# A change to a kernel

A Trainium2 kernel in raw Bass. Each change is traced through the code before it is run; then its result is given, and at the end why.

## The inputs

The reference program's inputs, by name, type and shape:

~~~text
x: float32 [3125, 128]
src: int32 [100000]
dst: int32 [100000]
edge_type_8: int32 [100000]
edge_weight1: float32 [100000, 1]
L0_gnn_W1l: float32 [128, 128]
L0_gnn_b1: float32 [128]
L0_gnn_W1r: float32 [128, 128]
L0_gnn_W2l: float32 [128, 128]
L0_gnn_b2: float32 [128]
L0_gnn_W2r: float32 [128, 128]
L1_gnn_q_w0: float32 [128, 128]
L1_gnn_q_b0: float32 [128]
L1_gnn_k_w0: float32 [128, 128]
L1_gnn_k_b0: float32 [128]
L1_gnn_v_w0: float32 [128, 128]
L1_gnn_v_b0: float32 [128]
L1_gnn_s_w0: float32 [128, 128]
L1_gnn_s_b0: float32 [128]
L1_gnn_q_w1: float32 [128, 128]
L1_gnn_q_b1: float32 [128]
L1_gnn_k_w1: float32 [128, 128]
L1_gnn_k_b1: float32 [128]
L1_gnn_v_w1: float32 [128, 128]
L1_gnn_v_b1: float32 [128]
L1_gnn_s_w1: float32 [128, 128]
L1_gnn_s_b1: float32 [128]
L2_gnn_Wq: float32 [128, 128]
L2_gnn_bq: float32 [128]
L2_gnn_Wk: float32 [128, 128]
L2_gnn_bk: float32 [128]
L2_gnn_Wv: float32 [128, 128]
L2_gnn_bv: float32 [128]
L2_gnn_Wo: float32 [128, 128]
L2_gnn_bo: float32 [128]
L2_gnn_edge_bias: float32 [8, 8]
L2_gnn_W1: float32 [128, 128]
L2_gnn_b1: float32 [128]
L2_gnn_W2: float32 [128, 128]
L2_gnn_b2: float32 [128]
L2_gnn_g1: float32 [128]
L2_gnn_be1: float32 [128]
L2_gnn_g2: float32 [128]
L2_gnn_be2: float32 [128]
L3_gnn_W1: float32 [128, 128]
L3_gnn_b1: float32 [128]
L3_gnn_W2: float32 [128, 128]
L3_gnn_b2: float32 [128]
~~~

## The kernel

This version passes the check below. Parts that the changes do not touch are left out, as marked.

~~~python
from contextlib import ExitStack
import concourse.bass as bass
from concourse import mybir
F32 = mybir.dt.float32
BF16 = mybir.dt.bfloat16
F8 = mybir.dt.float8e4
I32 = mybir.dt.int32
U8 = mybir.dt.uint8
ALU = mybir.AluOpType
ACT = mybir.ActivationFunctionType
AX = mybir.AxisListType
P = 128
N = 3125
E = 100000
D = 128
HEADS = 8
CH = D // HEADS
TYPES = 8
NB = 25
NX = N // NB
NP = P
NODES = NP * NB
EVEN = 112
GROUP = 14
GROUPS = 56
RING = 3
OUT = 2
LOOPS = GROUPS // RING
# ... lines 29 to 34 stand in the diff
REST = E - FULL * STEPS
LO = 64
HI = NODES // LO
AW = D + 2 * HEADS
PER_BANK = 4
BLOCKS = [(b, min(b + PER_BANK, NB)) for b in range(0, NB, PER_BANK)]
NBLK = len(BLOCKS)
QBUF = 3
# ... lines 43 to 47 left out
SUM, ATT, MAX = "sum", "att", "max"
KINDS = [SUM, SUM, ATT, ATT, ATT, MAX, MAX]
PASSES = len(KINDS)
# ... lines 51 to 62 left out
def in_stages(phase, after=0):
# ... lines 64 to 68 left out
def out_last(phase, after=0):
# ... lines 70 to 74 left out
def ordered(phase, order, after=0):
# ... lines 76 to 79 left out
def job_plan():
    plan, at, done, by_vector, taken = {}, 0, [], [], {False: 0, True: 0}
    for phase, stages in PHASES.items():
        for stage, b in in_stages(phase):
            for name in stages[stage]:
# ... lines 85 to 87 left out
                plan[name, b] = (at, n)
                for _ in range(n):
                    taken[on_vector] += 1
                    done.append(taken[on_vector])
                    by_vector.append(on_vector)
                at += n
    return plan, done, by_vector
def gnn_kernel(nc, A):
    JOB, TAKEN, BY_VECTOR = job_plan()
    MARK = {}
    NORM = {}
    def job_end(name, b):
        first, n = JOB[name, b]
        return TAKEN[first + n - 1]
    ctx = ExitStack()
    with ctx:
        def sb(name, shape, dt=F32):
            return ctx.enter_context(nc.sbuf_tensor(name, shape, dt))
        def sem(name):
            return ctx.enter_context(nc.semaphore(name))
# ... lines 108 to 114 stand in the diff
        sorted_edges = dram("sorted_edges", [EPAD, 4], I32)
# ... lines 116 to 124 stand in the diff
        out_att = outs[:, :].rearrange("p (s j w) -> p s j w", s=OUT, j=GROUP)
        work = sb("work", [P, 8192])
        XR = sb("XR", [P, NB, D])
        H = sb("H", [P, NB, D])
        KEEP = sb("KEEP", [P, NB * D])
        src_i = sb("src_i", [P, STEPS], I32)
        dst_i = sb("dst_i", [P, STEPS], I32)
        flags = sb("flags", [P, GROUPS, GROUP + 1])
        bias = sb("bias", [P, STEPS, HEADS])
        W = sb("W", [P, 20, D])
        brow3 = sb("brow3", [3, LINEAR, D], BF16)
        affine = sb("affine", [P, 4, D])
        ebias = sb("ebias", [P, TYPES, HEADS])
# ... lines 138 to 141 left out
        lo_iota_i = sb("lo_iota_i", [P, LO], I32)
        part_i = sb("part_i", [P, 1], I32)
        head_i = sb("head_i", [P, 1], I32)
        zero_bf = sb("zero_bf", [P, PAIR * LO], BF16)
        bias_row = sb("bias_row", [P, 4 * D])
        near_idx = sb("near_idx", [P, RING, 2, GROUP], I32)
        LO_AT = RING * GROUP * D
        HI_AT = LO_AT + GROUP * LO
        hot_lo = arena[:, LO_AT:HI_AT].bitcast(BF16).rearrange("p (b j n) -> p b j n", b=2, j=GROUP)
        hot_hi = arena[:, HI_AT:HI_AT + GROUP * HI].bitcast(BF16).rearrange("p (b j n) -> p b j n", b=2, j=GROUP)
        DECAY_AT, SUMS_AT = HI_AT + GROUP * HI, HI_AT + GROUP * HI + (GROUP + 1) * D
# ... lines 153 to 158 stand in the diff
        sort_below = sb("sort_below", [P, SEVERAL])
        row4 = sb("row4", [P, 4], I32)
        rank_one = sb("rank_one", [P, 1], I32)
        before = sb("before", [P, 1], I32)
        small = sb("small", [P, 16])
# ... lines 164 to 171 left out
        head_w = sb("head_w", [P, 3, HEADS])
# ... lines 173 to 176 left out
        info = sb("info", [P, 5, NB])
        last_i = sb("last_i", [P, NB], I32)
        bn_st = sb("bn_st", [P, NB, 6])
        mean_var = sb("mean_var", [P, NB, 2])
        var = sb("var", [P, NB])
        root = sb("root", [P, NB])
        rinv = sb("rinv", [P, NB])
        rden = sb("rden", [P, NB, HEADS])
        UA = sb("UA", [P, 2, 2, HEADS, GROUP + 1])
        MLS = sb("MLS", [P, RING, 2, HEADS, GROUP + 1])
        MS, LS = MLS[:, :, 0, :, :], MLS[:, :, 1, :, :]
        fences = sb("fences", [P, 2, HEADS, GROUP + 1])
        DE = sb("DE", [P, 2, 2, HEADS, GROUP])
        LD = sb("LD", [P, 2, HEADS, GROUP + 1])
        last_rows = arena[0:NP, 0:NB * AW]
        kvq = arena[0:NP, NB * AW:NB * AW + QBUF * PER_BANK * 3 * D].rearrange(
            "p (s i f) -> p s i f", s=QBUF, f=3 * D)
        T1 = outs[:, 0:NB * D].rearrange("p (i f) -> p i f", f=D)
        aT = work[:, 0:NODES]
        T2 = work[:, NB * D:2 * NB * D].rearrange("p (i f) -> p i f", f=D)
        KN = KEEP[:, :].rearrange("p (i f) -> p i f", f=D)
        def node_rows(k):
            w = AW if KINDS[k] == ATT else D
            return last_rows[:, 0:NB * w].rearrange("p (i f) -> p i f", f=w)
        dstf, bound, rank, column_no, later, equal = (work[:, i * STEPS:(i + 1) * STEPS] for i in range(6))
        rank_i = bound.bitcast(I32)
        column_no_i = later.bitcast(I32)
        part_less_i = rank[:, 0:P].bitcast(I32)
        below = arena[:, 0:SEVERAL * STEPS // 4].bitcast(U8).rearrange("p (a t) -> p a t", a=SEVERAL)
        other_i = arena[:, 7 * STEPS:8 * STEPS].bitcast(I32)
        other = arena[:, 8 * STEPS:9 * STEPS]
        edges_back = arena[:, 0:4 * STEPS].bitcast(I32).rearrange("p (t c) -> p t c", c=4)
        MORE_AT = NB * P + STEPS + GROUP * TYPES * (1 + HEADS)
        bias_flat = bias[:, :, :].rearrange("p t h -> p (t h)")
        brow = bias_flat[0:1, NB * P:NB * P + 17 * D].rearrange("p (i f) -> p i f", f=D)
        LOW_AT = NB * P + STEPS
        brow_low = work[0:1, LOW_AT:LOW_AT + LINEAR * D].bitcast(BF16).rearrange("p (a i f) -> p a i f", a=2, f=D)
        brow_rest = work[0:1, LOW_AT + LINEAR * D:LOW_AT + 2 * LINEAR * D].rearrange("p (i f) -> p i f", f=D)
        GD, GS = GROUP * D, (GROUP + 1) * D
        far_q = {k: (KEEP[:, 0:GD] if k == 4 else H[:, 0:GROUP, :].rearrange("p j f -> p (j f)"))
                 .rearrange("p (j f) -> p j f", j=GROUP) for k in range(PASSES) if KINDS[k] == ATT}
        dB = [work[:, b * GS:(b + 1) * GS] for b in range(2)]
        OS = [work[:, (2 + b) * GS:(3 + b) * GS] for b in range(2)]
        lohi = work[:, 0:2 * STEPS].rearrange("p (a t) -> p a t", a=2)
        lohi_i = work[:, 2 * STEPS:4 * STEPS].bitcast(I32).rearrange("p (a t) -> p a t", a=2)
        typef = work[:, NB * P:NB * P + STEPS]
        type_i = work[:, 6 * STEPS:7 * STEPS].bitcast(I32)
        hot_ty = work[:, NB * P + STEPS:NB * P + STEPS + GROUP * TYPES].rearrange("p (j k) -> p j k", k=TYPES)
        bias_k = work[:, NB * P + STEPS + GROUP * TYPES:MORE_AT].rearrange(
            "p (j h k) -> p j h k", k=TYPES, h=HEADS)
# ... lines 227 to 230 left out
        banks_ps = ctx.enter_context(nc.psum_tensor("banks_ps", [P, 4 * 512], F32))
        bank = [banks_ps[:, b * 512:(b + 1) * 512] for b in range(4)]
        pair_ps = ctx.enter_context(nc.psum_tensor("pair_ps", [P, 4 * 512], F32))
        hist_ps, flag_ps = pair_ps[:, 0:512], pair_ps[:, 512:1024]
        iota_ps = flag_ps[:, 384:384 + LO]
        ebias_ps = flag_ps[:, 448:448 + HEADS * TYPES].rearrange("p (h k) -> p h k", k=TYPES)
        cin_ps, cout_ps = pair_ps[:, 1024:1536], pair_ps[:, 1536:2048]
        msg = banks_ps[:, 0:GS]
        prod = pair_ps[:, 0:GD].rearrange("p (j f) -> p j f", j=GROUP)
        next_q = pair_ps[:, GD:GS]
        LA = banks_ps[:, GS:GS + HEADS * (GROUP + 1)].rearrange("p (h t) -> p h t", h=HEADS)
        s_x = [sem(f"x_loaded{b}") for b in range(NBLK)]
        s_spare = sem("spare_rows_filled")
        s_edges = sem("edges_loaded")
        s_weights = sem("weights_loaded")
        s_parts = sem("bias_parts_laid")
        s_const = sem("constants_made")
# ... lines 248 to 255 left out
        s_brow = sem("bias_rows_spread")
        s_root = sem("roots_taken")
        s_norm = sem("norm_scaled")
# ... lines 259 to 265 stand in the diff
        s_spilled = sem("unsorted_stored")
        s_other = sem("other_edges_loaded")
        s_rank = sem("rank_steps")
# ... lines 269 to 277 left out
        s_weigh = sem("weights_exped")
# ... lines 279 to 285 left out
        s_kvq = [sem(f"kvq_stored{i}") for i in range(QBUF)]
# ... lines 287 to 292 left out
        s_node = [sem(f"node_rows_landed{b}") for b in range(NBLK)]
        s_out = sem("output_stored")
        def uses(s, g=GROUPS):
# ... lines 296 to 303 stand in the diff
            return sum(KINDS[j] != ATT for j in range(k)) * GROUPS + g + 1
        def per_att(k, each):
            return sum(each(j) for j in range(k) if KINDS[j] == ATT) * GROUPS
        A_STEPS = {k: 6 + (k == 4) for k in range(PASSES)}
        B_STEPS = 3
        att_base = {k: per_att(k, lambda j: A_STEPS[j] + B_STEPS) for k in range(PASSES)}
        weigh_base = {k: per_att(k, lambda j: 3) for k in range(PASSES)}
        rows_base = {k: per_att(k, lambda j: 2) + scanned(k, -1) for k in range(PASSES)}
        far_base = {k: per_att(k, lambda j: 2) for k in range(PASSES)}
        def after_a(k, g, i):
            first = A_STEPS[k] * g + B_STEPS * (g - 1)
            if isinstance(g, int) and g == 0:
                first = 0
            return first + att_base[k] + i
        def after_b(k, g, i):
            na = GROUPS if isinstance(g, int) and g == GROUPS - 1 else g + 2
# ... lines 320 to 329 left out
        FIRST_BIAS = {2: "L1_gnn_k_b0", 3: "L1_gnn_k_b1", 4: "L2_gnn_bk"}
# ... lines 331 to 336 left out
            return k + 1
        def att_number(k):
            return [j for j in range(PASSES) if KINDS[j] == ATT].index(k)
# ... lines 340 to 346 stand in the diff
        def node_count(k, b):
            return 16 * (BLOCKS[b][1] - BLOCKS[b][0]) * (k + 1)
        def slot_out(k, g):
            return (out_att if KINDS[k] == ATT else out_plain)[:, g % OUT, :, :]
        block = ctx.enter_context(nc.Block())
        @block.vector
        def _(v):
            done = [0]
            def step(ins, mark=None):
                done[0] += 1
                ins.then_inc(s_vec, 1)
                v.wait_ge(s_vec, done[0])
                if mark:
                    MARK[mark] = done[0]
            def ready(semaphore, value):
                if not (isinstance(value, int) and value == 0):
# ... lines 363 to 365 left out
            def spread(a, b, last=D):
                b0, b1 = BLOCKS[b]
                return a[0:NP, b0:b1].unsqueeze(2).to_broadcast([NP, b1 - b0, last])
            roots = {}
            def moments(name, src, b):
                b0, b1 = BLOCKS[b]
                for i in range(b0, b1):
                    ins = v.bn_stats(bn_st[0:NP, i, :], src[0:NP, i, :])
                step(ins)
                for i in range(b0, b1):
                    ins = v.bn_aggr(mean_var[0:NP, i, :], bn_st[0:NP, i, :])
# ... lines 377 to 380 left out
            def rectified(src, dst, b):
                for i in range(*BLOCKS[b]):
                    ins = v.tensor_scalar(dst[0:NP, i, :], src[0:NP, i, :], mean_var[0:NP, i, 0:1], 0.0,
# ... lines 384 to 389 left out
            def mapped(name, src, dst, b, row, more, mark=None):
                for i in range(*BLOCKS[b]):
                    ins = v.scalar_tensor_tensor(src[0:NP, i, :], src[0:NP, i, :], mean_var[0:NP, i, 0:1],
# ... lines 393 to 395 left out
                for i in range(*BLOCKS[b]):
                    ins = v.scalar_tensor_tensor(dst[0:NP, i, :], src[0:NP, i, :], rinv[0:NP, i:i + 1], more(i),
                                                 ALU.mult, ALU.add)
                step(ins, mark)
            RANK_FIRST, RANK_EACH = 5, 2 + 3 * (STEPS // SEVERAL)
            def rank_edges():
                def counted(ins, n):
                    ins.then_inc(s_rank, 1)
# ... lines 404 to 409 left out
                with v.Fori(0, P) as j:
                    at = j * RANK_EACH + RANK_FIRST
# ... lines 412 to 423 left out
                first = RANK_FIRST + P * RANK_EACH
# ... lines 425 to 482 left out
            step(v.tensor_copy(small[:, 0:1], before[:, :]))
            step(v.tensor_tensor(small[:, 1:2], dstf[:, 0:1], small[:, 0:1], ALU.is_equal))
            step(v.tensor_tensor(small[:, 2:3], dstf[:, 0:1], dstf[:, STEPS - 1:STEPS], ALU.is_equal))
            step(v.tensor_tensor(small[:, 3:4], small[:, 1:2], small[:, 2:3], ALU.mult))
            step(v.tensor_copy(tails[:, 1, :], small[:, 1:2].to_broadcast([P, P])))
            step(v.tensor_copy(tails[:, 0, :], small[:, 3:4].to_broadcast([P, P])), "whole")
            step(v.tensor_tensor(typef, dstf, dstf[:, 0:1].to_broadcast([P, STEPS]), ALU.is_equal))
            step(v.tensor_reduce(small[:, 7:8], typef, AX.X, ALU.add))
            step(v.tensor_copy(small[:, 8:9], part_i[:, :]))
            step(v.tensor_tensor(head_i[:, :], small[:, 7:8], small[:, 8:9], ALU.add), "heads")
            step(v.tensor_single_scalar(lohi_i[:, 0, :], dst_i[:, :], LO - 1, ALU.bitwise_and))
            step(v.tensor_single_scalar(lohi_i[:, 1, :], dst_i[:, :], LO.bit_length() - 1, ALU.arith_shift_right))
            step(v.tensor_scalar(dst_i[:, :], dst_i[:, :], float(N - 1), None, ALU.min))
            step(v.tensor_copy(dstf, dst_i[:, :]))
            by_window = dstf.rearrange("p (g j) -> p g j", j=SPAN)
            ahead = work[:, 5 * STEPS:6 * STEPS].rearrange("p (g j) -> p g j", j=SPAN)
# ... lines 499 to 504 stand in the diff
            v.wait_ge(s_far, 1)
            step(v.tensor_copy(iota_ps, lo_iota[:, :]))
            def plain_group(k, g):
                ops = (ALU.mult, ALU.add) if KINDS[k] == SUM else (ALU.add, ALU.max)
# ... lines 509 to 516 left out
            def hots(g, part):
                b = g % 2
                first = g * GROUP
# ... lines 520 to 522 left out
                v.tensor_tensor(hot[:, b, :, :],
                                lohi[:, part, first:first + GROUP].unsqueeze(2).to_broadcast([P, GROUP, width]),
                                iota_ps[:, 0:width].unsqueeze(1).to_broadcast([P, GROUP, width]),
                                ALU.is_equal).then_inc(s_hot, 1)
            def edge_bias(g, part):
                first = g * GROUP
                g3 = g * 3
                ready(s_bias, g3 + part)
                if part == 0:
                    v.tensor_tensor(hot_ty[:, :, :],
                                    typef[:, first:first + GROUP].unsqueeze(2).to_broadcast([P, GROUP, TYPES]),
                                    iota_ps[:, 0:TYPES].unsqueeze(1).to_broadcast([P, GROUP, TYPES]),
                                    ALU.is_equal).then_inc(s_bias, 1)
                elif part == 1:
                    v.tensor_tensor(bias_k,
                                    hot_ty.unsqueeze(2).to_broadcast([P, GROUP, HEADS, TYPES]),
                                    ebias_ps.unsqueeze(1).to_broadcast([P, GROUP, HEADS, TYPES]),
                                    ALU.mult).then_inc(s_bias, 1)
                else:
                    v.tensor_reduce(bias[:, first:first + GROUP, :], bias_k, AX.X, ALU.add).then_inc(s_bias, 1)
            def part_a(k, g):
                s, b, first = g % RING, g % 2, g * GROUP
                n = 0
                def chain(ins):
                    nonlocal n
                    n += 1
                    ins.then_inc(s_att, 1)
                    v.wait_ge(s_att, after_a(k, g, n))
                wide = [P, GROUP, D]
# ... lines 552 to 557 stand in the diff
                chain(v.tensor_reduce(scores, prod.rearrange("p j (h c) -> p j h c", c=CH), AX.X, ALU.add))
                if k == 4:
                    chain(v.tensor_tensor(scores, scores, bias[:, first:first + GROUP, :], ALU.add))
                chain(v.tensor_tensor_scan(flat(MS[:, s, :, :]), flat(fences[:, b, :, :]), flat(UA[:, b, 1, :, :]), 0.0,
                                           ALU.add, ALU.max))
                chain(v.tensor_tensor(UA[:, b, 0, :, 1:GROUP + 1], MS[:, s, :, 0:GROUP],
                                      fences[:, b, :, 1:GROUP + 1], ALU.add))
                chain(v.tensor_tensor(DE[:, b, :, :, :], UA[:, b, :, :, 1:GROUP + 1],
# ... lines 566 to 571 stand in the diff
                s, b = g % RING, g % 2
                n = 0
                def chain(ins):
                    nonlocal n
                    n += 1
                    ins.then_inc(s_att, 1)
                    v.wait_ge(s_att, after_b(k, g, n))
                v.wait_ge(s_weigh, g * 3 + (weigh_base[k] + 3))
                v.wait_ge(s_on, g + (att_number(k) * GROUPS + 1))
                chain(v.tensor_tensor_scan(flat(LS[:, s, :, :]), flat(LD[:, b, :, :]), flat(LA), 0.0,
                                           ALU.mult, ALU.add))
                vals = ring[:, s, :, D:2 * D].rearrange("p j (h c) -> p j h c", c=CH)
                wts = LA[:, :, 1:GROUP + 1].rearrange("p h j -> p j h").unsqueeze(3).to_broadcast(
                    [P, GROUP, HEADS, CH])
                chain(v.tensor_tensor(by_edge(msg).rearrange("p j (h c) -> p j h c", c=CH), vals, wts,
                                      ALU.mult))
                if g >= 2:
                    v.wait_ge(s_rows, rows_base[k] + 2 * (g - 1))
                chain(v.tensor_tensor_scan(OS[b], dB[b], msg, 0.0, ALU.mult, ALU.add))
                assert n == B_STEPS
            def carry_scan(k):
                v.wait_ge(s_cin, cin_count(k))
                turned = cin_ps[:, 0:3 * P].rearrange("p (a q) -> p a q", a=3)
                if KINDS[k] == SUM:
                    step(v.tensor_tensor_scan(carT[:, 0, :], whole[:, :], turned[:, 0, :], 0.0, ALU.mult, ALU.add))
                elif KINDS[k] == MAX:
                    step(v.tensor_tensor_scan(carT[:, 0, :], fenceT[:, :], turned[:, 0, :], NEG, ALU.add, ALU.max))
                else:
# ... lines 600 to 603 left out
                    step(v.tensor_tensor(carE[:, 0, :], carE[:, 0, :], m, ALU.subtract))
                    step(v.tensor_tensor(carE[:, 1, :], turned[:, 1, :], m, ALU.subtract), f"carry_in{k}")
                    v.wait_ge(s_cexp, att_number(k) + 1)
# ... lines 607 to 615 left out
            def join_heads(k):
# ... lines 617 to 631 left out
                v.wait_ge(s_hexp, att_number(k) + 1)
# ... lines 633 to 657 left out
            def prepare_weights():
# ... lines 659 to 666 left out
                for i, part in enumerate(parts):
                    step(v.tensor_copy(part, rest), "biases")
                    if i < 2:
                        step(v.tensor_tensor(brow_rest, rest, part, ALU.subtract))
                        rest = brow_rest
            def run_pass(k):
                if KINDS[k] != ATT:
                    for g in range(GROUPS):
                        if k == 0 and g == GROUPS // 2:
                            finish_setup()
                        if k == 0 and g == GROUPS * 3 // 4:
                            prepare_weights()
# ... lines 679 to 684 stand in the diff
                            part_a(k, g + 1)
                        part_b(k, g)
                    b = (GROUPS - 1) % 2
                    step(v.tensor_copy(tails[:, 0, :], column(OS[b], GROUP)))
                    for i, a in ((1, MS), (2, LS)):
                        step(v.tensor_copy(tails[:, i, :].rearrange("p (h c) -> p h c", c=CH),
                                           a[:, (GROUPS - 1) % RING, :, GROUP].unsqueeze(2).to_broadcast([P, HEADS, CH])),
# ... lines 692 to 694 left out
            def degrees():
                v.wait_ge(s_hist, GROUPS + 2)
                step(v.tensor_copy(hist_pairs[:, :], hist_ps[0:PAIR * HI, 0:PAIR * LO]), "pairs")
                v.wait_ge(s_hist, GROUPS + 3)
# ... lines 699 to 703 left out
                step(v.tensor_copy(small[0:HI, 4:5], flag_ps[0:HI, 256:257]))
                step(v.tensor_scalar(end_sb[:, :], end_sb[:, :], small[0:HI, 4:5], None, ALU.add), "info")
# ... lines 706 to 714 left out
            def joined(k, b, name):
                v.wait_ge(s_node[b], node_count(k, b))
                rows3 = tiles(node_rows(k), b)
# ... lines 718 to 722 left out
            def attended(k, b, mark=None):
                b0, b1 = BLOCKS[b]
                v.wait_ge(s_node[b], node_count(k, b))
                rows3 = tiles(node_rows(k), b)
# ... lines 727 to 735 left out
            def projected(k, name, b, n_w):
                b0, b1 = BLOCKS[b]
                used = kvq_count(k, b) - 16 * kvq_stores(b)
                if b == 0:
                    v.wait_ge(s_brow, 16 * (att_number(k) + 1))
                if used:
                    v.wait_ge(s_kvq[b % QBUF], used)
# ... lines 743 to 751 left out
            def clear_carries(k, name):
                v.wait_ge(s_evict, job_end(name, NBLK - 1))
# ... lines 754 to 867 left out
        def _(act):
# ... lines 869 to 875 left out
            def laid(name, b, dst, func=ACT.Copy):
# ... lines 877 to 882 left out
            def rectified_sum(name, b, dst):
                act.wait_ge(s_vec, MARK[f"{name}_{b}"])
                rows3 = dst[0:NP, BLOCKS[b][0]:BLOCKS[b][1], :]
                act.activation(rows3, rows3, ACT.Relu).then_inc(s_act, 1)
# ... lines 887 to 890 left out
            def scale_rows(name, b):
                act.wait_ge(s_vec, MARK[f"rinv_{name}_{b}"])
                for i in range(*BLOCKS[b]):
                    ins = act.activation(H[0:NP, i, :], H[0:NP, i, :], ACT.Copy, scale=rinv[0:NP, i:i + 1])
                ins.then_inc(s_norm, 1)
                scaled[0] += 1
# ... lines 897 to 903 stand in the diff
                act.activation(LD[:, b, :, 1:GROUP + 1], DE[:, b, 0, :, :], ACT.Exp).then_inc(s_weigh, 1)
                act.activation(dB[b].rearrange("p (h c t) -> p h c t", h=HEADS, c=CH)[:, :, :, 1:GROUP + 1],
                               DE[:, b, 0, :, :].unsqueeze(2).to_broadcast([P, HEADS, CH, GROUP]), ACT.Exp)\
                    .then_inc(s_weigh, 1)
            def carry_on(s, to):
                act.activation(LA[:, :, 1:GROUP + 1], DE[:, to, 1, :, :], ACT.Exp).then_inc(s_weigh, 1)
                act.copy(LA[:, :, 0], LS[:, s, :, GROUP])
                act.copy(column(msg, 0), column(OS[1 - to], GROUP)).then_inc(s_on, 1)
            def lay_rows(k, s, b, g, store_done):
                act.wait_ge(s_att, after_b(k, g, B_STEPS))
                if not (isinstance(g, int) and g == GROUPS - 1):
                    carry_on(s, 1 - b)
                act.wait_ge(s_store[b], store_done)
                act.copy(out_att[:, b, :, 0:D], by_edge(OS[b])).then_inc(s_rows, 1)
                act.copy(out_att[:, b, :, D:AW].rearrange("p j (a h) -> p j a h", a=2),
                         MLS[:, s, :, :, 1:GROUP + 1].rearrange("p a h j -> p j a h")).then_inc(s_rows, 1)
# ... lines 920 to 933 stand in the diff
            def begin_carry(k):
                weigh(k, 0, 0)
                act.wait_ge(s_vec, MARK[f"cleared{k}"])
                carry_on(RING - 1, 0)
            def near_pass(k):
                lay_queries(k, 0, 0, 0)
                begin_carry(k)
                lay_queries(k, 1, 1, 1)
                for g in range(GROUPS):
                    if g + 1 < GROUPS:
                        weigh(k, (g + 1) % 2, g + 1)
                    if g + 2 < GROUPS:
                        lay_queries(k, (g + 2) % RING, g % 2, g + 2)
                    lay_rows(k, g % RING, g % 2, g, stored(k, g))
            def far_pass(k):
                for s in range(RING):
                    stage_far(k, s, s * GROUP)
                lay_far(k, 0, 0, 0)
                begin_carry(k)
                lay_far(k, 1, 1, 1)
                def far_group(s, b, g, store_done):
                    weigh(k, 1 - b, g + 1)
                    lay_far(k, (s + 2) % RING, b, g + 2)
                    lay_rows(k, s, b, g, store_done)
                    stage_far(k, s, (g + RING) * GROUP)
                SIX = RING * OUT
                whole_sixes = (GROUPS - RING) // SIX
# ... lines 961 to 963 left out
                for g in range(whole_sixes * SIX, GROUPS):
                    if g + 1 < GROUPS:
                        weigh(k, (g + 1) % 2, g + 1)
                    if g + 2 < GROUPS:
                        lay_far(k, (g + 2) % RING, g % 2, g + 2)
                    lay_rows(k, g % RING, g % 2, g, stored(k, g))
                    if g + RING < GROUPS:
                        stage_far(k, g % RING, (g + RING) * GROUP)
            def run_pass(k):
                if KINDS[k] == ATT:
# ... lines 974 to 978 left out
                act.wait_ge(s_act, job_end({0: "T_h0", 1: "T_h1", 5: "up4", 6: "lin5"}[k], NBLK - 1))
                if k == 5:
                    act.wait_ge(s_evict, job_end("down4", NBLK - 1))
                for g in range(GROUPS + 1):
                    if g:
                        act.wait_ge(s_agg, scanned(k, g - 1))
                        act.wait_ge(s_store[(g - 1) % OUT], stored(k, g - 1))
                        act.copy(out_plain[:, (g - 1) % OUT, :, :], by_edge(sums_plain)).then_inc(s_rows, 1)
                    if g < GROUPS:
# ... lines 988 to 991 left out
                        act.copy(column(msg, 0), column(sums_plain, GROUP) if g else zero_bf[:, 0:D])                            .then_inc(s_spread, 1)
            def carry_exps(k):
                act.wait_ge(s_vec, MARK[f"carry_in{k}"])
                act.activation(carE[:, :, :], carE[:, :, :], ACT.Exp).then_inc(s_cexp, 1)
                act.wait_ge(s_vec, MARK[f"head_in{k}"])
                act.activation(head_w[:, 1:3, :], head_w[:, 1:3, :], ACT.Exp).then_inc(s_hexp, 1)
# ... lines 998 to 1075 left out
        def _(pe):
# ... lines 1077 to 1080 left out
            def turn(name, b, src):
                b0, b1 = BLOCKS[b]
                ps = open_bank(JOB[name, b][0])
                for i in range(b0, b1):
                    ins = pe.transpose(ps[:, (i - b0) * NP:(i - b0 + 1) * NP], src[0:NP, i, 0:D], ident[0:NP, 0:NP])
                ins.then_inc(s_pe, 1)
            def linear(name, b, xt, w_at, xt_name, b_at=None):
# ... lines 1088 to 1093 left out
                for i in range(b0, b1):
                    ins = pe.matmul(ps[:, (i - b0) * D:(i - b0 + 1) * D], xt[:, i * NP:(i + 1) * NP], W[:, w_at, :],
                                    start=b_at is None, stop=b_at is None or i == b1 - 1)
                ins.then_inc(s_pe, 1)
# ... lines 1098 to 1104 left out
            def carry_turns(k):
# ... lines 1106 to 1108 left out
                else:
                    pe.wait_ge(s_rows, rows_base[k] + GROUPS)
                for i in range(n):
                    src = tails[:, i, :] if KINDS[k] == ATT else out_plain[:, OUT - 1, GROUP - 1, :]
                    ins = pe.transpose(cin_ps[:, i * P:(i + 1) * P], src, ident[:, :])
                ins.then_inc(s_cin, 1)
                pe.wait_ge(s_vec, MARK[f"carry{k}"])
                for i in range(n):
                    ins = pe.transpose(cout_ps[:, i * P:(i + 1) * P], tails[:, i, :], ident[:, :])
                ins.then_inc(s_cout, 1)
            def count_degrees(g):
                pe.wait_ge(s_hot, (g + 1) * 2)
                for j in range(0, GROUP, PAIR):
                    ins = pe.matmul(hist_ps[0:PAIR * HI, 0:PAIR * LO],
# ... lines 1123 to 1125 left out
                ins.then_inc(s_hist, 1)
            def join_pairs():
                pe.wait_ge(s_vec, MARK["pairs"])
                for i in range(PAIR):
                    ins = pe.matmul(hist_ps[0:HI, 256:256 + LO], ident[0:PAIR * HI, i * HI:(i + 1) * HI],
                                    hist_pairs[:, i * LO:(i + 1) * LO], start=i == 0, stop=i == PAIR - 1)
                ins.then_inc(s_hist, 1)
# ... lines 1133 to 1138 left out
            pe.matmul(flag_ps[:, 301:302], carT[:, 1, :], small[:, 9:10], start=True, stop=True).then_inc(s_order, 1)
# ... lines 1140 to 1143 left out
            pe.matmul(flag_ps[:, 300:301], carT[:, 1, :], small[:, 5:6], start=True, stop=True).then_inc(s_far, 1)
# ... lines 1145 to 1229 left out
        def _(sp):
            def by_part(a):
                return a.rearrange("(p i) f -> p i f", i=NB)
            def block_of(a, b):
                return by_part(a)[:, BLOCKS[b][0]:BLOCKS[b][1], :]
            sp.dma_start(XR[NX:NP, :, :], by_part(A["x"])[0:NP - NX, :, :]).then_inc(s_spare, 16)
            for b, (b0, b1) in enumerate(BLOCKS):
                for p0, p1 in ((0, EVEN), (EVEN, NX)):
                    sp.dma_start(XR[p0:p1, b0:b1, :], block_of(A["x"], b)[p0:p1, :, :]).then_inc(s_x[b], 16)
            sp.wait_ge(s_vec, MARK["pads"])
            for dst, name in ((src_i, "src"), (dst_i, "dst"), (type_i, "edge_type_8")):
                by_row = A[name][0:FULL * STEPS].rearrange("(p t) -> p t", t=STEPS)
                for p0, p1 in ((0, EVEN), (EVEN, FULL)):
                    sp.dma_start(dst[p0:p1, :], by_row[p0:p1, :]).then_inc(s_edges, 16)
# ... lines 1244 to 1249 left out
            for b, (b0, b1) in enumerate(BLOCKS):
                sp.wait_ge(s_norm, NORM["h0", b])
                sp.dma_start(block_of(table[0], b), H[0:NP, b0:b1, :]).then_inc(s_table, 16)
            for i, n in enumerate(W_ORDER):
                sp.dma_start(W[:, i, :], A[n]).then_inc(s_weights, 16)
            for i, n in enumerate(B_ORDER):
                sp.dma_start(brow[:, i, :], A[n].unsqueeze(0)).then_inc(s_weights, 16)
            for i, n in enumerate(AFFINE):
                sp.dma_start(affine[:, i, :], A[n].partition_broadcast(P)).then_inc(s_weights, 16)
            sp.dma_start(ebias[:, :, :].rearrange("p k h -> p (k h)"),
                         A["L2_gnn_edge_bias"].rearrange("k h -> (k h)").partition_broadcast(P))\
                .then_inc(s_weights, 16)
            sp.dma_start(colb[:, :], A["L2_gnn_b1"].unsqueeze(1), allow_slow_non_contiguous=True)\
                .then_inc(s_weights, 16)
            def store_rows(k):
                w = AW if KINDS[k] == ATT else D
                dst = rows[KINDS[k]].rearrange("(p t) f -> p (t f)", t=STEPS)
                for g in range(GROUPS):
                    if KINDS[k] == ATT:
                        sp.wait_ge(s_rows, rows_base[k] + 2 * (g + 1))
                    else:
                        sp.wait_ge(s_rows, rows_base[k] + g + 1)
                    sp.dma_start(dst[:, g * (GROUP * w):(g + 1) * (GROUP * w)],
                                 slot_out(k, g).rearrange("p j f -> p (j f)")).then_inc(s_store[g % OUT], 16)
            def spread_biases(k):
                first, n = bi[FIRST_BIAS[k]], 3 + (k != 4)
# ... lines 1276 to 1298 stand in the diff
                    sp.dma_start(block_of(table[k], b), H[0:NP, b0:b1, :]).then_inc(s_table, 16)
            store_rows(0)
            sp.wait_ge(s_vec, MARK["biases"])
            for i in range(2):
                sp.dma_start(brow3[1 + i:2 + i, :, :], brow_low[:, i, :, :]).then_inc(s_parts, 16)
            sp.dma_start(bias_rows.rearrange("(o n) -> o n", o=1),
                         brow[:, :, :].rearrange("p i f -> p (i f)")).then_inc(s_brows, 16)
            sp.wait_ge(s_vec, MARK["info"])
            for i, a in enumerate((deg_sb, end_sb)):
                sp.dma_start(node_info[i].rearrange("(h l) -> h l", l=LO), a[:, :]).then_inc(s_info, 16)
            sp.wait_ge(s_info, 32)
            for i in range(2):
                sp.dma_start(info[0:NP, i, :], node_info[i, 0:NODES].rearrange("(p i) -> p i", i=NB))\
# ... lines 1312 to 1314 left out
            sp.wait_ge(s_brows, 16)
# ... lines 1316 to 1324 left out
            for b, (b0, b1) in enumerate(BLOCKS):
                sp.wait_ge(s_norm, NORM["h5", b])
                sp.dma_start(block_of(table[5], b), H[0:NP, b0:b1, :]).then_inc(s_table, 16)
# ... lines 1328 to 1330 left out
            for b, (b0, b1) in enumerate(BLOCKS):
                sp.wait_ge(s_vec, MARK[f"result_{b}"])
                for p0, p1 in ((0, EVEN), (EVEN, NX)):
                    sp.dma_start(block_of(A["out"], b)[p0:p1, :, :], XR[p0:p1, b0:b1, :]).then_inc(s_out, 16)
            sp.wait_ge(s_out, 32 * NBLK)
        @block.gpsimd
        def _(pool):
# ... lines 1338 to 1345 left out
                               pattern=[[-1, P]], channel_multiplier=1).then_inc(s_const, 1)
            pool.affine_select(out=upper[:, :], in_=upper[:, :], compare_op=ALU.is_gt, fill=0.0, base=0,
                               pattern=[[1, HI]], channel_multiplier=-1).then_inc(s_const, 1)
# ... lines 1349 to 1354 stand in the diff
                for j in range(GROUP):
                    fetch(ring[:, s, j, :], table[k], near_idx[:, s, 0, j:j + 1], s_land[s])
                if not (isinstance(g, int) and g == 0):
# ... lines 1358 to 1365 stand in the diff
                        pool.wait_ge(s_kvq[b % QBUF], kvq_count(k, b))
                else:
                    pool.wait_ge(s_table, table_count(k))
                if KINDS[k] != ATT:
                    for g in range(GROUPS):
                        if g >= RING:
                            pool.wait_ge(s_spread, scanned(k, g - RING))
                        for j in range(GROUP):
                            fetch(ring_plain[:, g % RING, j, :], table[k], src_i[:, g * GROUP + j:g * GROUP + j + 1],
                                  s_land[g % RING])
                    return
                with pool.If(slow > 0):
# ... lines 1378 to 1382 left out
                    for g in range(LOOPS * RING, GROUPS):
                        far_group(k, g % RING, g)
                with pool.Else():
                    for g in range(GROUPS):
# ... lines 1387 to 1395 stand in the diff
                    pool.wait_ge(s_vec, MARK["heads"])
                for o in range(OUT):
                    pool.wait_ge(s_store[o], stored(k + 1, 0))
                fetch(head[:, 0:w], rows[KINDS[k]], head_i[:, 0:1], s_head)
                pool.wait_ge(s_vec, MARK[f"head{k}"])
                pool.indirect_dma_start(rows[KINDS[k]], bass.IndirectOffsetOnAxis(ap=head_i[:, 0:1], axis=0),
# ... lines 1402 to 1405 left out
                for b, (b0, b1) in enumerate(BLOCKS):
                    for i in range(b0, b1):
                        fetch(node_rows(k)[:, i, :], rows[KINDS[k]], last_i[0:NP, i:i + 1], s_node[b])
            def place_edges():
                first, each = 5, 2 + 3 * (STEPS // SEVERAL)
                pool.dma_start(dst_unsorted.rearrange("(p t) -> p t", t=STEPS), dst_i[:, :]).then_inc(s_spilled, 16)
                pool.wait_ge(s_spilled, 16)
                pool.dma_start(other_i, dst_unsorted[0:STEPS].partition_broadcast(P)).then_inc(s_other, 16)
                with pool.Fori(1, P) as j:
                    pool.wait_ge(s_rank, j * each + first)
                    pool.dma_start(other_i, dst_unsorted[bass.ds(j * STEPS, STEPS)].partition_broadcast(P))\
# ... lines 1417 to 1457 left out
~~~

## The check

Each version is built for the chip and then run in the instruction-level simulator with its race detector on. The run must end, and the outputs must be finite and agree with the reference within bounds. A version can fail by a data race, a semaphore race, a deadlock, NaN or inf, wrong values, a read of memory that it has not written, or a refusal by the build. The simulator fills memory that was never written with NaN and refuses most reads of bytes that still belong to an earlier tile.

## Change 1, to the kernel above

~~~diff
--- before.py
+++ after.py
@@ -29,6 +29,11 @@
 SPAN = GROUP
 SEVERAL = 28
 PAIR = 2
+SHARE = 4
+CHUNK = 4
+QROWS = 2 * CHUNK
+SPANS = GROUPS // SHARE
+MOVES = SHARE + 1
 STEPS = GROUP * GROUPS
 EPAD = P * STEPS
 FULL = E // STEPS
@@ -108,7 +113,8 @@
         def dram(name, shape, dt=F32):
             return nc.dram_tensor(name, shape, dt, kind="Internal").ap()
         table = {k: dram(f"table{k}", [NODES, 2 * D if KINDS[k] == ATT else D]) for k in range(PASSES)}
-        qtable = {k: dram(f"qtable{k}", [NODES, 2 * D]) for k in range(PASSES) if KINDS[k] == ATT}
+        qtable = {k: dram(f"qtable{k}", [NODES, D]) for k in range(PASSES) if KINDS[k] == ATT}
+        qchunks = {k: dram(f"qchunks{k}", [NODES // CHUNK - 1, QROWS * D]) for k in qtable}
         rows = {SUM: dram("rows_plain", [EPAD, D]), ATT: dram("rows_att", [EPAD, AW])}
         rows[MAX] = rows[SUM]
         dst_unsorted = dram("dst_unsorted", [EPAD], I32)
@@ -116,9 +122,9 @@
         node_info = dram("node_info", [2, HI * LO])
         bias_rows = dram("bias_rows", [BIASES * D])
         WINDOW_AT = RING * GROUP * 2 * D
-        arena = sb("arena", [P, WINDOW_AT + RING * 2 * D])
+        arena = sb("arena", [P, WINDOW_AT + 2 * QROWS * D])
         ring = arena[:, 0:RING * GROUP * 2 * D].rearrange("p (s j w) -> p s j w", s=RING, j=GROUP)
-        window = arena[:, WINDOW_AT:WINDOW_AT + RING * 2 * D].rearrange("p (s w) -> p s w", s=RING)
+        window = arena[:, WINDOW_AT:WINDOW_AT + 2 * QROWS * D].rearrange("p (s r f) -> p s r f", s=2, r=QROWS)
         ring_plain = arena[:, 0:RING * GROUP * D].rearrange("p (s j w) -> p s j w", s=RING, j=GROUP)
         outs = sb("outs", [P, OUT * GROUP * AW])
         out_plain = outs[:, 0:OUT * GROUP * D].rearrange("p (s j w) -> p s j w", s=OUT, j=GROUP)
@@ -153,6 +159,10 @@
         decay_plain = arena[:, DECAY_AT:SUMS_AT]
         sums_plain = arena[:, SUMS_AT:SUMS_AT + (GROUP + 1) * D]
         late = sb("late", [P, STEPS], U8)
+        next_on = sb("next_on", [P, GROUPS], U8)
+        chunk_on = sb("chunk_on", [P, 2, SPANS], U8)
+        chunk_i = sb("chunk_i", [P, SPANS], I32)
+        chunk_bit = sb("chunk_bit", [P, 2, SPANS], I32)
         unsorted_i = sb("unsorted_i", [P, 1], I32)
         slow_i = sb("slow_i", [P, 1], I32)
         sort_half = sb("sort_half", [P, P])
@@ -259,7 +269,10 @@
         s_table = sem("tables_stored")
         s_idx = sem("indices_staged")
         s_land = [sem(f"rows_landed{s}") for s in range(RING)]
-        s_window = [sem(f"windows_landed{s}") for s in range(RING)]
+        s_window = [sem(f"windows_landed{s}") for s in range(2)]
+        s_begun = sem("first_window_seen")
+        s_moved = sem("windows_moved_on")
+        s_chunks = sem("query_chunks_stored")
         s_query = sem("edge_queries_landed")
         s_laid = sem("queries_laid")
         s_order = sem("order_checked")
@@ -296,8 +309,10 @@
             return len(range(s, g, RING))
         def landed(k, g):
             return 16 * GROUP * (k * uses(g % RING) + uses(g % RING, g) + 1)
-        def window_landed(k, g):
-            return 16 * (att_number(k) * uses(g % RING) + uses(g % RING, g) + 1)
+        def window_landed(k, span):
+            return 16 * (att_number(k) * (SPANS // 2) + span // 2 + 1)
+        def window_moved(k, g):
+            return att_number(k) * (MOVES * SPANS) + g // SHARE * MOVES + 2 + g % SHARE
         def stored(k, g):
             return 16 * (k * (GROUPS // OUT) + g // OUT)
         def scanned(k, g):
@@ -340,7 +355,7 @@
         def table_count(k):
             return 16 * NBLK * sum(KINDS[j] != ATT for j in range(k + 1))
         def kvq_stores(b):
-            return 3 + 2 * (b == 0) + (b == NBLK - 1)
+            return 2
         def kvq_count(k, b):
             mine = range(b % QBUF, NBLK, QBUF)
             return 16 * (att_number(k) * sum(kvq_stores(i) for i in mine) + sum(kvq_stores(i) for i in mine if i <= b))
@@ -499,6 +514,17 @@
             step(v.tensor_tensor(ahead, by_window, by_window[:, :, 0:1].to_broadcast([P, STEPS // SPAN, SPAN]),
                                  ALU.subtract))
             step(v.tensor_reduce(small[:, 5:6], ahead, AX.XY, ALU.max))
+            starts = by_window[:, :, 0]
+            moved = sort_half[:, 1:GROUPS]
+            step(v.tensor_tensor(moved, starts[:, 1:GROUPS], starts[:, 0:GROUPS - 1], ALU.subtract))
+            step(v.tensor_reduce(small[:, 10:11], moved, AX.X, ALU.max))
+            step(v.tensor_tensor(small[:, 5:6], small[:, 5:6], small[:, 10:11], ALU.max))
+            step(v.tensor_scalar(next_on[:, 1:GROUPS], moved, 0.0, None, ALU.is_gt))
+            firsts = dst_i[:, :].rearrange("p (a t) -> p a t", a=SPANS)[:, :, 0]
+            step(v.tensor_single_scalar(chunk_i[:, :], firsts, CHUNK.bit_length() - 1, ALU.arith_shift_right))
+            for i in range(2):
+                step(v.tensor_single_scalar(chunk_bit[:, i, :], firsts, 2 >> i, ALU.bitwise_and))
+            step(v.tensor_scalar(chunk_on[:, :, :], chunk_bit[:, :, :], 0.0, None, ALU.is_gt))
             step(v.tensor_scalar(small[:, 5:6], small[:, 5:6], 1.0, None, ALU.is_gt), "far")
             step(v.tensor_copy(lohi[:, :, :], lohi_i[:, :, :]))
             step(v.tensor_copy(lo_iota[:, :], lo_iota_i[:, :]))
@@ -552,6 +578,8 @@
                 v.wait_ge(s_laid, g + (att_number(k) * GROUPS + 1))
                 chain(v.copy_predicated(prod, late[:, first:first + GROUP].unsqueeze(2).to_broadcast(wide),
                                         next_q.unsqueeze(1).to_broadcast(wide)))
+                if g + 1 < GROUPS:
+                    move_on(k, g + 1)
                 v.wait_ge(s_land[s], landed(k, g))
                 chain(v.tensor_tensor(prod, prod, ring[:, s, :, 0:D], ALU.mult))
                 scores = UA[:, b, 1, :, 1:GROUP + 1].rearrange("p h j -> p j h")
@@ -566,6 +594,19 @@
                                       MS[:, s, :, 1:GROUP + 1].unsqueeze(1).to_broadcast([P, 2, HEADS, GROUP]),
                                       ALU.subtract))
                 assert n == A_STEPS[k]
+            def move_on(k, g):
+                rows3, span = window[:, g // SHARE % 2, :, :], g // SHARE
+                at = window_moved(k, g)
+                def moved(by, left, mask, n):
+                    if n > 1:
+                        v.wait_ge(s_moved, n - 1)
+                    v.copy_predicated(rows3[:, 0:left, :], mask.unsqueeze(2).to_broadcast([P, left, D]),
+                                      rows3[:, by:by + left, :]).then_inc(s_moved, 1)
+                if g % SHARE == 0:
+                    moved(2, SHARE + 2, chunk_on[:, 0, span:span + 1], at - 1)
+                    moved(1, SHARE + 1, chunk_on[:, 1, span:span + 1], at)
+                else:
+                    moved(1, SHARE + 1 - g % SHARE, next_on[:, g:g + 1], at)
             def flat(a):
                 return a.rearrange("p h t -> p (h t)")
             def part_b(k, g):
@@ -679,6 +720,8 @@
                         plain_group(k, g)
                     v.wait_ge(s_agg, scanned(k, GROUPS - 1))
                 else:
+                    v.wait_ge(s_begun, att_number(k) + 1)
+                    move_on(k, 0)
                     part_a(k, 0)
                     for g in range(GROUPS):
                         if g + 1 < GROUPS:
@@ -897,7 +940,7 @@
                 NORM[name, b] = scaled[0]
             def stage_far(k, s, first):
                 act.copy(near_idx[:, s, 0, :], src_i[:, bass.ds(first, GROUP)]).then_inc(s_idx, 1)
-                act.activation(near_idx[:, s, 1, :], dst_i[:, bass.ds(first, GROUP)], ACT.Copy, scale=2.0)\
+                act.activation(near_idx[:, s, 1, :], dst_i[:, bass.ds(first, GROUP)], ACT.Copy)\
                     .then_inc(s_idx, 1)
             def weigh(k, b, g):
                 act.wait_ge(s_att, after_a(k, g, A_STEPS[k]))
@@ -920,14 +963,22 @@
             def lay_fences(b, g):
                 act.copy(fences[:, b, :, :],
                          flags[:, bass.ds(g, 1), :].to_broadcast([P, HEADS, GROUP + 1]))
+            def last_max(s, b, g):
+                ins = act.copy(UA[:, b, 1, :, 0], MS[:, (s - 1) % RING, :, GROUP])
+                if isinstance(g, int) and g == 0:
+                    ins.then_inc(s_begun, 1)
             def lay_queries(k, s, b, g):
-                act.copy(UA[:, b, 1, :, 0], MS[:, (s - 1) % RING, :, GROUP])
+                first_of = g // SHARE + 1 if g else 0
+                if g == 0 or g % SHARE == SHARE - 1 and g + 1 < GROUPS:
+                    act.wait_ge(s_window[first_of % 2], window_landed(k, first_of))
+                last_max(s, b, g)
                 lay_fences(b, g)
-                act.wait_ge(s_window[s], window_landed(k, g))
-                act.copy(next_q, window[:, s, D:2 * D])
-                act.copy(prod, window[:, s, 0:D].unsqueeze(1).to_broadcast([P, GROUP, D])).then_inc(s_laid, 1)
+                rows3 = window[:, g // SHARE % 2, :, :]
+                act.wait_ge(s_moved, window_moved(k, g))
+                act.copy(next_q, rows3[:, 1, :])
+                act.copy(prod, rows3[:, 0, :].unsqueeze(1).to_broadcast([P, GROUP, D])).then_inc(s_laid, 1)
             def lay_far(k, s, b, g):
-                act.copy(UA[:, b, 1, :, 0], MS[:, (s - 1) % RING, :, GROUP])
+                last_max(s, b, g)
                 lay_fences(b, g)
                 act.wait_ge(s_query, (g + (att_number(k) * GROUPS + 1)) * (16 * GROUP))
                 act.copy(prod, far_q[k]).then_inc(s_laid, 1)
@@ -1276,23 +1327,17 @@
                 sp.dma_start(bias_row[:, 0:n * D], bias_rows[first * D:(first + n) * D].partition_broadcast(P))\
                     .then_inc(s_brow, 16)
             def store_kvq(k, name):
-                at, after = by_part(qtable[k][:, 0:D]), by_part(qtable[k][:, D:2 * D])
                 for b, (b0, b1) in enumerate(BLOCKS):
                     rows3 = kvq[:, b % QBUF, 0:b1 - b0, :]
                     queries = rows3[:, :, 2 * D:3 * D]
                     done = s_kvq[b % QBUF]
                     sp.wait_ge(s_evict, job_end(name, b))
                     sp.dma_start(block_of(table[k], b), rows3[:, :, 0:2 * D]).then_inc(done, 16)
-                    sp.dma_start(at[:, b0:b1, :], queries).then_inc(done, 16)
-                    if b == 0:
-                        sp.dma_start(after[:, 0:b1 - 1, :], queries[:, 1:b1, :]).then_inc(done, 16)
-                        for p0, p1 in ((0, EVEN), (EVEN, NP - 1)):
-                            sp.dma_start(after[p0:p1, NB - 1, :], queries[1 + p0:1 + p1, 0, :]).then_inc(done, 16)
-                    else:
-                        sp.dma_start(after[:, b0 - 1:b1 - 1, :], queries).then_inc(done, 16)
-                    if b == NBLK - 1:
-                        sp.dma_start(after[NP - 1:NP, NB - 1, :], queries[NP - 1:NP, b1 - b0 - 1, :])\
-                            .then_inc(done, 16)
+                    sp.dma_start(block_of(qtable[k], b), queries).then_inc(done, 16)
+                for b in range(NBLK - QBUF, NBLK):
+                    sp.wait_ge(s_kvq[b % QBUF], kvq_count(k, b))
+                pairs = bass.AP(qtable[k].tensor, 0, [[CHUNK * D, NODES // CHUNK - 1], [1, QROWS * D]])
+                sp.dma_start(qchunks[k], pairs).then_inc(s_chunks, 16)
             def store_linear(k, name):
                 for b, (b0, b1) in enumerate(BLOCKS):
                     sp.wait_ge(s_act, job_end(name, b))
@@ -1349,6 +1394,9 @@
             def fetch(dst, tab, idx, done):
                 pool.indirect_dma_start(dst, None, tab, bass.IndirectOffsetOnAxis(ap=idx, axis=0))\
                     .then_inc(done, 16)
+            def fetch_window(k, span):
+                fetch(window[:, span % 2, :, :].rearrange("p r f -> p (r f)"), qchunks[k],
+                      chunk_i[:, span:span + 1], s_window[span % 2])
             def far_group(k, s, g):
                 pool.wait_ge(s_idx, g * 2 + (far_base[k] + 2))
                 pool.nop(nofuse=True)
@@ -1358,8 +1406,7 @@
                     pool.wait_ge(s_laid, g + att_number(k) * GROUPS)
                     pool.nop(nofuse=True)
                 for j in range(GROUP):
-                    fetch(far_q[k][:, j, :], qtable[k].rearrange("n (a f) -> (n a) f", a=2),
-                          near_idx[:, s, 1, j:j + 1], s_query)
+                    fetch(far_q[k][:, j, :], qtable[k], near_idx[:, s, 1, j:j + 1], s_query)
             def run_pass(k):
                 if KINDS[k] == ATT:
                     for b in range(NBLK - QBUF, NBLK):
@@ -1387,9 +1434,13 @@
                         s, first = g % RING, g * GROUP
                         if g >= RING:
                             pool.wait_ge(s_att, after_b(k, g - RING, 2))
-                        fetch(window[:, s, :], qtable[k], dst_i[:, first:first + 1], s_window[s])
+                        if g % SHARE == SHARE - 2 and g + 2 < GROUPS:
+                            fetch_window(k, (g + 2) // SHARE)
                         for j in range(GROUP):
                             fetch(ring[:, s, j, :], table[k], src_i[:, first + j:first + j + 1], s_land[s])
+                        if g == 0:
+                            pool.wait_ge(s_chunks, 16 * (att_number(k) + 1))
+                            fetch_window(k, 0)
             def fetch_nodes(k):
                 w = AW if KINDS[k] == ATT else D
                 if k == 0:
~~~

### Trace

1. The diff, hunk by hunk.
- Constants: SHARE=4, CHUNK=4, QROWS=8, SPANS=56//4=14, MOVES=5.
- DRAM: `qtable` becomes [3200,128]; `qchunks` is new, [799,1024] per attention pass.
- `arena` goes from 10752+768 to 10752+2048 columns; `window` becomes [P,2,8,128].
- New tiles `next_on`, `chunk_on`, `chunk_i`, `chunk_bit`.
- `s_window` shrinks to 2; `s_begun`, `s_moved`, `s_chunks` are new.
- `window_landed` counts spans, and `window_moved` is added. `kvq_stores` returns 2.
- Vector setup derives moves and chunk indices, using `sort_half` and `small[:,10:11]`.
- `part_a` calls `move_on(k, g + 1)`; `run_pass` waits on `s_begun` and calls `move_on(k, 0)`.
- Scalar: scale 2.0 is dropped, `last_max` is added, and `lay_queries` reads rows 0 and 1 of the moved window.
- Sync: `store_kvq` stores one query copy, then builds `qchunks`.
- Pool: one window per four groups; far fetches use the plain `qtable`.

2. Chunk geometry. The source pattern is `[[CHUNK * D, 799], [1, 1024]]`. Row c begins at element 512c and holds nodes 4c..4c+7. The last row, 798, ends at node 3199, inside 3200. `dst_i` is clipped to 3124, so `chunk_i` is at most 781. In bounds. The source overlaps itself while the destination names each element once; the Trainium skill's page on DMA permits a repeating source. 799=17·47 puts the copy on one engine with 799 runs of 4 KiB, far below 65,535 descriptors.

3. Does the shifting keep the right rows? Take d=4c+3 with a move at every group. The first shift is by 2, rows 0..5 from 2..7. The second is by 1, rows 0..4 from 1..5; row 0 is now 4c+3 and row 4 is 4c+7. Group 1 keeps 4 rows, group 2 keeps 3, group 3 keeps 2, taken from rows 1..2. At group 3, rows 0 and 1 are 4c+6 and 4c+7, start and successor. Eight rows suffice exactly.

4. Are masks right? `chunk_bit[:,i]` ands with `2 >> i`: 2, then 1, matching the shifts by 2 and 1. `firsts` takes element 0 of each run of 784/14=56 edges, four groups of 14. `next_on[g]` is starts[g]-starts[g-1]>0. A difference of 2 would break a shift by one, but the new maximum goes into `small[:, 5:6]` before `is_gt` 1.0, so that case takes the far path. Column 0 of `next_on` is unwritten; group 0 uses `chunk_on`, so it is never read.

5. Setup storage. `by_window` views `dstf`, and `lohi` overwrites it only after these steps. Each is a `step`, so same-engine reads follow a semaphore wait. Any later uses of `sort_half` and `small` column 10 would be in omitted lines. `moved` spans 55 columns of a [P,128] tile. No printed reader conflicts.

6. In-place overlap in `copy_predicated(rows3[:, 0:left], mask, rows3[:, by:by+left])`. Could a two-port mode split it and spoil the second half? The Trainium skill's VectorE page limits that split to ops with a single source; this one streams a mask and data. Destination lies below source, so ascending order reads each element before its overwrite. Mask is uint8 with zero steps, the same kind as `late`. All operands start at partition 0.

7. `s_moved`. Per pass 14·5=70. Group 0 gives counts 1 and 2, group 1 gives 3, group 3 gives 5, group 4 gives 6 and 7, group 55 gives 65+2+3=70. Each move waits for n-1, closing read-after-write between consecutive shifts. The next pass starts with n=71 waiting for 70. Values agree with `window_moved`.

8. First window. Pool fetches group 0's rows, waits `s_chunks` at 16·(a+1), then fetches span 0. Scalar waits `s_window[0]`, performs `last_max`, increments `s_begun`, then waits `s_moved` 2. Vector waits `s_begun`, moves twice, and `s_moved` reaches 2. Neither waits on a later event of the other. Vector's access is ordered after landing through Scalar's wait.

9. Later windows. Pool at g=2 fetches span 1 into slot 1, with no wait from `g >= RING`. Scalar `lay_queries(3)` waits for `s_window[1]` before raising `s_laid`; Vector's `part_a(3)` waits on that `s_laid` and only then runs `move_on(4)`. For the last, Pool g=50 fetches span 13 and Scalar waits in `lay_queries(51)`. Spans 1..13 are fetched at g=2,6,...,50; g=54 fails 56<56. Seven fetches per parity match `SPANS // 2`.

10. Slot reuse. Pool at g=6 fetches span 2 into slot 0 after `after_b(k, 3, 2)`. Part_b(3) follows part_a(3), which waited for `s_laid` of group 3, so Scalar's last reads of slot 0 are finished. The shift for group 3 was awaited by that same `lay_queries(3)`. `move_on(4)` uses slot 1. At g=50 the wait is for group 47, the last of span 11. Ordered.

11. Within a slot: can `move_on(g+1)` overwrite rows Scalar still reads? It follows `s_laid` for g, raised by the copy from row 0; the row 1 copy precedes it on Scalar's strict FIFO. Scalar's `lay_queries(g+2)` comes after `weigh(g+1)`, for which `part_a(g+1)` issued `move_on(g+2)`. No cycle.

12. Stores. Each block issues exactly two DMAs on `s_kvq`, matching `kvq_stores` 2. Before the chunk copy, Sync waits on blocks 4, 5, 6, slots 1, 2, 0, each at its full running total. All of `qtable` has landed. Pool keeps its own `s_kvq` waits for `table` and the arena overlay. `kvq` ends at 3600+4608=8208, below the window at 10752.

13. `sums_plain` ends at 6972+1920+1920=10812, 60 columns into window slot 0. The old window began at the same column. Span 0 of pass 2 is fetched after chunks that depend on projections following pass 1; pass 5 begins after pass 4's rows are joined. Ordered by data flow.

14. Far mode. Vector runs `move_on` there too, over a window nobody fetched, and the rest of slot 0 may be unwritten. `lay_far` never reads it, so query values stay right, but a strict unwritten-read check could object. With average degree 32, a start jump above 1 in 14 edges needs a node with about 13 edges or fewer, rare for uniform edges. The real input is not printed. Far indices with scale one match a 128-wide `qtable`.

15. Space. Growth is 5120 bytes of arena plus about 250 bytes. The visible tiles come to roughly 204 KB against about 212,992 usable; several tiles are omitted, so the total cannot be formed. This stays a real risk.

16. Weighing: no certain fault appears. The riskiest access is the in-place shift of a window just landed by DMA, closed by `act.wait_ge(s_window[first_of % 2], ...)` ahead of `s_laid` or `s_begun`. Remaining doubts are SBUF space, then far mode's unfetched window. The forecast is a pass.

Verdict before the run: it passes the check (chance of passing: 76 in 100).

### Result

The version passed the check. It also gave the right result on a Trainium2 chip.

## Why change 1 passed

A near version was refused by the build:

~~~text
AssertionError: indirect_dma_start: the indexed AP [[128, 3196], [1, 640]] (in_ when in_offset is given, out when out_offset is given) must be contiguous. The chip reads each indexed row at base + index * (product of the sizes after the offset axis) and ignores the AP's strides. Index a contiguous view instead, for example flatten the tensor and multiply the indices by the real row stride.
  line 1355, in gnn_kernel: @block.gpsimd
  line 1459, in _: run_pass(k)
  line 1410, in run_pass: fetch(window[:, half, :, :].rearrange("p r f -> p (r f)"), qwindows[k],
  line 1369, in fetch: pool.indirect_dma_start(dst, None, tab, bass.IndirectOffsetOnAxis(ap=idx, axis=0))\
~~~

From that version to this one (the hunks that bear on the fault; 12 others are left out):

~~~diff
--- before.py
+++ after.py
@@ -31,6 +31,8 @@
 PAIR = 2
 SHARE = 4
-QROWS = SHARE + 1
+CHUNK = 4
+QROWS = 2 * CHUNK
 SPANS = GROUPS // SHARE
+MOVES = SHARE + 1
 STEPS = GROUP * GROUPS
 EPAD = P * STEPS
@@ -113,5 +115,5 @@
         table = {k: dram(f"table{k}", [NODES, 2 * D if KINDS[k] == ATT else D]) for k in range(PASSES)}
         qtable = {k: dram(f"qtable{k}", [NODES, D]) for k in range(PASSES) if KINDS[k] == ATT}
-        qwindows = {k: bass.AP(qtable[k].tensor, 0, [[D, NODES - QROWS + 1], [1, QROWS * D]]) for k in qtable}
+        qchunks = {k: dram(f"qchunks{k}", [NODES // CHUNK - 1, QROWS * D]) for k in qtable}
         rows = {SUM: dram("rows_plain", [EPAD, D]), ATT: dram("rows_att", [EPAD, AW])}
         rows[MAX] = rows[SUM]
@@ -514,5 +520,10 @@
             step(v.tensor_reduce(small[:, 10:11], moved, AX.X, ALU.max))
             step(v.tensor_tensor(small[:, 5:6], small[:, 5:6], small[:, 10:11], ALU.max))
-            step(v.tensor_scalar(ahead_one[:, 1:GROUPS], moved, 0.0, None, ALU.is_gt))
+            step(v.tensor_scalar(next_on[:, 1:GROUPS], moved, 0.0, None, ALU.is_gt))
+            firsts = dst_i[:, :].rearrange("p (a t) -> p a t", a=SPANS)[:, :, 0]
+            step(v.tensor_single_scalar(chunk_i[:, :], firsts, CHUNK.bit_length() - 1, ALU.arith_shift_right))
+            for i in range(2):
+                step(v.tensor_single_scalar(chunk_bit[:, i, :], firsts, 2 >> i, ALU.bitwise_and))
+            step(v.tensor_scalar(chunk_on[:, :, :], chunk_bit[:, :, :], 0.0, None, ALU.is_gt))
             step(v.tensor_scalar(small[:, 5:6], small[:, 5:6], 1.0, None, ALU.is_gt), "far")
             step(v.tensor_copy(lohi[:, :, :], lohi_i[:, :, :]))
@@ -585,10 +596,16 @@
                 assert n == A_STEPS[k]
             def move_on(k, g):
-                rows3, left = window[:, g // SHARE % 2, :, :], QROWS - g % SHARE
-                if window_moved(k, g) > 1:
-                    v.wait_ge(s_shift, window_moved(k, g) - 1)
-                v.copy_predicated(rows3[:, 0:left, :],
-                                  ahead_one[:, g:g + 1].unsqueeze(2).to_broadcast([P, left, D]),
-                                  rows3[:, 1:left + 1, :]).then_inc(s_shift, 1)
+                rows3, span = window[:, g // SHARE % 2, :, :], g // SHARE
+                at = window_moved(k, g)
+                def moved(by, left, mask, n):
+                    if n > 1:
+                        v.wait_ge(s_moved, n - 1)
+                    v.copy_predicated(rows3[:, 0:left, :], mask.unsqueeze(2).to_broadcast([P, left, D]),
+                                      rows3[:, by:by + left, :]).then_inc(s_moved, 1)
+                if g % SHARE == 0:
+                    moved(2, SHARE + 2, chunk_on[:, 0, span:span + 1], at - 1)
+                    moved(1, SHARE + 1, chunk_on[:, 1, span:span + 1], at)
+                else:
+                    moved(1, SHARE + 1 - g % SHARE, next_on[:, g:g + 1], at)
             def flat(a):
                 return a.rearrange("p h t -> p (h t)")
@@ -1313,4 +1335,8 @@
                     sp.dma_start(block_of(table[k], b), rows3[:, :, 0:2 * D]).then_inc(done, 16)
                     sp.dma_start(block_of(qtable[k], b), queries).then_inc(done, 16)
+                for b in range(NBLK - QBUF, NBLK):
+                    sp.wait_ge(s_kvq[b % QBUF], kvq_count(k, b))
+                pairs = bass.AP(qtable[k].tensor, 0, [[CHUNK * D, NODES // CHUNK - 1], [1, QROWS * D]])
+                sp.dma_start(qchunks[k], pairs).then_inc(s_chunks, 16)
             def store_linear(k, name):
                 for b, (b0, b1) in enumerate(BLOCKS):
@@ -1369,4 +1395,7 @@
                 pool.indirect_dma_start(dst, None, tab, bass.IndirectOffsetOnAxis(ap=idx, axis=0))\
                     .then_inc(done, 16)
+            def fetch_window(k, span):
+                fetch(window[:, span % 2, :, :].rearrange("p r f -> p (r f)"), qchunks[k],
+                      chunk_i[:, span:span + 1], s_window[span % 2])
             def far_group(k, s, g):
                 pool.wait_ge(s_idx, g * 2 + (far_base[k] + 2))
@@ -1406,10 +1435,11 @@
                         if g >= RING:
                             pool.wait_ge(s_att, after_b(k, g - RING, 2))
-                        if g % SHARE == 0:
-                            half = g // SHARE % 2
-                            fetch(window[:, half, :, :].rearrange("p r f -> p (r f)"), qwindows[k],
-                                  dst_i[:, first:first + 1], s_window[half])
+                        if g % SHARE == SHARE - 2 and g + 2 < GROUPS:
+                            fetch_window(k, (g + 2) // SHARE)
                         for j in range(GROUP):
                             fetch(ring[:, s, j, :], table[k], src_i[:, first + j:first + j + 1], s_land[s])
+                        if g == 0:
+                            pool.wait_ge(s_chunks, 16 * (att_number(k) + 1))
+                            fetch_window(k, 0)
             def fetch_nodes(k):
                 w = AW if KINDS[k] == ATT else D
~~~

The place most likely to break is the windowed fetch through `indirect_dma_start`. The near version gave it `qwindows`, an overlapping view of `qtable`: row step 128 elements, row length 640. The message prints that AP, `[[128, 3196], [1, 640]]`, and states the rule: each indexed row is read at base + index × the product of the sizes after the offset axis, and strides are ignored. Index d would have addressed element 640·d instead of 128·d.

Here `qchunks` is a DRAM tensor of its own, [799, 1024] and contiguous, so the index step 1024 is the real row length. The overlap moves into a plain copy, `sp.dma_start(qchunks[k], pairs)`, whose source may repeat elements by the Trainium skill's DMA page. That copy follows the three `s_kvq` waits, and Pool waits on `s_chunks` before its first window fetch.

Chunks start only at every fourth node, so `chunk_i` picks d >> 2, and the two `chunk_on` shifts supply d & 3. The worst start needs 3 + 3 group moves + the successor row, hence index 7 of `QROWS` = 8. The code also keeps the overlapping in-place shifts in order, each waiting on `s_moved` for n-1.

The trace in hindsight. The forecast was right. Steps 2, 3 and 4 decided the values: bounds, eight rows, the bits of d. Steps 7 to 12 recount correctly: 70 moves per pass, seven fetches per slot, slot reuse and the store waits.

The gap is that no step asked whether the table given to the indexed fetch is contiguous, the rule that refused the near version; step 2 described only the plain copy's pattern. Step 5 rests on left-out lines, and step 15's "roughly 204 KB" on an unprinted `LINEAR`. The build settles the space doubt. Step 14's doubt about the window in far mode also rests on left-out lines, and nothing printed shows that the far branch was run.

To carry over. When a table for an indexed DMA becomes an overlapping or strided view, check that the indexed AP is contiguous and that its index step equals the product of the sizes after the offset axis. When an overlap is materialised in coarser chunks, recount the rows the worst residue needs.
